# A change to a kernel

A Trainium2 kernel in raw Bass for eight cores. Each change is traced through the code before it is run; then its result is given, and at the end why.

## The inputs

From the reference program:

~~~python
kernel_name = 'mk_seq_postln_d1_jaxref_1024_f4db26'
def setup_inputs(seed: int = 0):
    np.random.seed(seed)
    _w = jnp.asarray
    def _L0_attn_setup():
        import jax, jax.numpy as jnp
        import numpy as np
        B, S, D, F = (4, 4096, 1024, 256)
        def _ln(x, g, b, eps=1e-05):
            m = x.mean(-1, keepdims=True)
            v = ((x - m) ** 2).mean(-1, keepdims=True)
            return (x - m) / jnp.sqrt(v + eps) * g + b
        key = jax.random.key(seed)
        ks = jax.random.split(key, 8)
        return {'x': jax.random.normal(ks[0], (B, S, D), jnp.float32), 'W_to': jax.random.normal(ks[1], (2 * F, D), jnp.float32) * 0.02, 'log_decay': jnp.zeros((F,), jnp.float32), 'frequencies': jax.random.normal(ks[2], (F,), jnp.float32) * 0.01, 'W_from': jax.random.normal(ks[3], (D, 2 * F), jnp.float32) * 0.02, 'ln1_g': jnp.ones((D,), jnp.float32), 'ln1_b': jnp.zeros((D,), jnp.float32), 'ln3_g': jnp.ones((D,), jnp.float32), 'ln3_b': jnp.zeros((D,), jnp.float32), 'W_ffn1': jax.random.normal(ks[4], (4 * D, D), jnp.float32) * 0.02, 'b_ffn1': jnp.zeros((4 * D,), jnp.float32), 'W_ffn2': jax.random.normal(ks[5], (D, 4 * D), jnp.float32) * 0.02, 'b_ffn2': jnp.zeros((D,), jnp.float32)}
    _L0_attn_in = _L0_attn_setup()
    def _L0_ffn_setup():
        import jax, jax.numpy as jnp
        import numpy as np
        E = 8
        H = 1024
        F = 1024
        K = 2
        B, T = (2, 1024)
        key = jax.random.key(seed)
        k1, k2, k3, k4 = jax.random.split(key, 4)
        return {'hidden_states': jax.random.normal(k1, (B, T, H), dtype=jnp.float32), 'router_weight': jax.random.normal(k2, (E, H), dtype=jnp.float32), 'gate_up_proj': jax.random.normal(k3, (E, 2 * F, H), dtype=jnp.float32), 'down_proj': jax.random.normal(k4, (E, H, F), dtype=jnp.float32)}
    _L0_ffn_in = _L0_ffn_setup()
    _d = {
        "L0_attn_x": _L0_attn_in["x"],
        "L0_attn_W_to": _L0_attn_in["W_to"],
        "L0_attn_log_decay": _L0_attn_in["log_decay"],
        "L0_attn_frequencies": _L0_attn_in["frequencies"],
        "L0_attn_W_from": _L0_attn_in["W_from"],
        "L0_attn_ln1_g": _L0_attn_in["ln1_g"],
        "L0_attn_ln1_b": _L0_attn_in["ln1_b"],
        "L0_attn_ln3_g": _L0_attn_in["ln3_g"],
        "L0_attn_ln3_b": _L0_attn_in["ln3_b"],
        "L0_attn_W_ffn1": _L0_attn_in["W_ffn1"],
        "L0_attn_b_ffn1": _L0_attn_in["b_ffn1"],
        "L0_attn_W_ffn2": _L0_attn_in["W_ffn2"],
        "L0_attn_b_ffn2": _L0_attn_in["b_ffn2"],
        "L0_ffn_router_weight": _L0_ffn_in["router_weight"],
        "L0_ffn_gate_up_proj": _L0_ffn_in["gate_up_proj"],
        "L0_ffn_down_proj": _L0_ffn_in["down_proj"],
    }
    _x0 = _d["L0_attn_x"]
    _d["L0_attn_x"] = jax.random.normal(jax.random.fold_in(jax.random.key(seed), 1), (8, 4096, 1024), dtype=_x0.dtype)
    del _x0
    return _d
~~~

## The kernel

This version passes the check below. Parts that the changes do not touch are left out, as marked.

~~~python
# ... lines 1 to 5 stand in the diff
from concourse.alu_op_type import AluOpType as OP
F32 = mybir.dt.float32
BF16 = mybir.dt.bfloat16
I32 = mybir.dt.int32
U32 = mybir.dt.uint32
AF = mybir.ActivationFunctionType
AX = mybir.AxisListType
D = 1024
S = 4096
T = 512
NT = S // T
KC = D // 128
FS = 256
DFF = 4096
NE = 8
# ... lines 21 to 27 stand in the diff
NR = 4
NFB = 6
def build():
    nc = bass.Bass("TRN2", target_bir_lowering=False)
    def din(name, shape):
        return nc.dram_tensor(name, shape, F32, kind="ExternalInput").ap()
    def scratch(name, shape, dt):
        return nc.dram_tensor(name, shape, dt, kind="Internal").ap()
    xin = din("xin", [NT, 4, 128, D])
    wto = din("wto", [128, KC * 512])
    wfr = din("wfr", [128, 4 * 1024])
    wff = din("wff", [16, 128, 4096])
    wrt = din("wrt", [128, KC * NE])
    wmo = din("wmo", [NE * 6 * 128, 4096])
    small = din("small", [128, 68])
    bf2 = din("bf2", [1, D])
# ... lines 44 to 51 stand in the diff
    def sem(name):
        return es.enter_context(nc.semaphore(name))
    with es:
        XR = [sb("XR%d" % b, [128, 4 * D]) for b in range(3)]
        X2 = sb("X2", [128, 4 * D])
        XNA = sb("XNA", [128, 4 * D], BF16)
        XNB = sb("XNB", [128, 4 * D], BF16)
        XTC = sb("XTC", [128, KC * T], BF16)
        XT3 = sb("XT3", [128, KC * T], BF16)
# ... lines 61 to 63 left out
        WFR = sb("WFR", [128, 4 * 1024], BF16)
        CF = sb("CF", [128, 2 * TBW])
        SF = sb("SF", [128, 2 * TBW])
        VR = sb("VR", [128, T])
        VI = sb("VI", [128, T])
        YR = sb("YR", [128, T])
        YI = sb("YI", [128, T])
        ZB = sb("ZB", [128, 4 * T], BF16)
        B2S = sb("B2S", [128, D])
        RT = sb("RT", [128, KC * NE], BF16)
        SMALL = sb("SMALL", [128, 68])
        ONESB = sb("ONESB", [128, 128], BF16)
        LT = sb("LT", [128, 128], BF16)
# ... lines 77 to 83 stand in the diff
        MV = sb("MV", [128, 8])
        VE = sb("VE", [128, 4])
        RS = sb("RS", [128, 4])
# ... lines 87 to 90 left out
        LGS = sb("LGS", [128, 32])
        MX = sb("MX", [128, 32])
        IX = sb("IX", [128, 32], U32)
        GAP = sb("GAP", [128, 4])
        TH = sb("TH", [128, 4])
# ... lines 96 to 102 left out
        SW = sb("SW", [128, 4])
        NSW = sb("NSW", [128, 4])
        RC = sb("RC", [128, 4])
        IDX = sb("IDX", [128, 8], I32)
        REC = sb("REC", [128, 8 * ENT])
# ... lines 108 to 110 left out
        LIDX = sb("LIDX", [128, NB], I32)
# ... lines 112 to 114 left out
        G1V, B1V, G3V, B3V = (SMALL[:, 8 * n:8 * n + 8] for n in range(4))
# ... lines 116 to 121 left out
        FB = [es.enter_context(nc.psum_tensor("FB%d" % n, [128, 512], F32)) for n in range(NFB)]
        CB = [es.enter_context(nc.psum_tensor("CB%d" % n, [128, 512], F32)) for n in range(2)]
        d_x = [sem("d_x%d" % b) for b in range(3)]
        d_small = sem("d_small")
        d_wts = sem("d_wts")
        d_slab = [sem("d_slab%d" % n) for n in range(NR)]
        d_cast = [sem("d_cast%d" % n) for n in range(NR)]
        d_scr = [sem("d_scr%d" % n) for n in range(NR)]
# ... lines 130 to 132 left out
        d_x1 = [sem("d_x1%d" % b) for b in range(3)]
# ... lines 134 to 136 left out
        s_seed = sem("s_seed")
        s_dec = sem("s_dec")
        v_n1 = sem("v_n1")
        t_t1 = sem("t_t1")
        s_t1 = sem("s_t1")
        t_sp = sem("t_sp")
# ... lines 143 to 150 left out
        t_f1 = sem("t_f1")
        s_gelu = sem("s_gelu")
        t_w2 = sem("t_w2")
# ... lines 154 to 159 stand in the diff
        s_lg = sem("s_lg")
        v_gap = sem("v_gap")
        s_th = sem("s_th")
        v_mask = sem("v_mask")
        t_rk = sem("t_rk")
        v_rk = sem("v_rk")
        v_idx = sem("v_idx")
# ... lines 167 to 177 stand in the diff
        s_silu = sem("s_silu")
        t_up = sem("t_up")
        v_h = sem("v_h")
# ... lines 181 to 183 left out
        def ch(buf, k, width=T):
            return buf[:, k * width:(k + 1) * width]
        def feat(buf, tb):
            return buf[:, tb * D:(tb + 1) * D]
        def field(buf, c):
            return buf[:].rearrange("p (r c) -> p r c", c=ENT)[:, :, c]
# ... lines 190 to 198 stand in the diff
                return None
            if p < 40 * NT:
                i, n = divmod(p, 40)
# ... lines 202 to 207 left out
        def front_uses(j, part_):
            return {"t1": [(s_t1, 4 * j + q + 1) for q in range(4)],
                    "sp0": [(v_prep, 2 * j + 1)] * 2, "sp1": [(v_prep, 2 * j + 2)] * 2,
                    "wf": [(v_x2, 8 * j + u + 1) for u in range(8)],
                    "t3": [(s_t3, 4 * j + q + 1) for q in range(4)]}[part_]
        def post_uses(i, part_):
            return {"t5": [(s_t5, 4 * i + q + 1) for q in range(4)], "lg": [(s_lg, i + 1)], "rk": [(v_rk, i + 1)]}[part_]
        first_use = {}
        def place(key, uses):
            first_use[key] = len(chain)
            chain.extend(uses)
# ... lines 219 to 236 stand in the diff
        def cbank(key, n=0):
            return CB[(first_use[key] + n) % 2]
        def cfree(key, n=0):
            u = first_use[key] + n - 2
# ... lines 241 to 243 left out
        def slab_done(u):
# ... lines 245 to 247 left out
            half, kr = divmod(n - 8, 4)
# ... lines 249 to 256 left out
        def _(E):
            for tb in range(4):
                E.dma_start(out=feat(XR[0], tb), in_=xin[0, tb]).then_inc(d_x[0], 16)
            E.wait_ge(v_far, 1)
            E.dma_start(out=lists.rearrange("(p r) c -> p (r c)", p=128), in_=G.bitcast(F32)[:, 0:(NE + 1) * REG // 128 * ENT]).then_inc(d_empty, 16)
            for j in (1, 2):
                for tb in range(4):
                    E.dma_start(out=feat(XR[j], tb), in_=xin[j, tb]).then_inc(d_x[j], 16)
            for i in range(NT):
                for n in range(16):
                    u = 16 * i + n
                    slot = ch(RING, u % NR, 4096)
                    if i == 0:
                        E.wait_ge(*slab_in(u))
                        E.dma_start(out=scr_ff[n], in_=slot).then_inc(d_scr[u % NR], 16)
                    else:
# ... lines 273 to 298 stand in the diff
            E.iota(out=TOK[:], pattern=[[128, 4]], base=0, channel_multiplier=1, allow_small_or_imprecise_dtypes=True)
# ... lines 300 to 305 stand in the diff
                        E.wait_ge(v_init, 2)
                    E.wait_ge(v_x2, 8 * j + 2 * tb + 2)
                    E.tensor_tensor(out=feat(XR[j % 3], tb), in0=feat(XR[j % 3], tb), in1=ch(X2, tb, D), op=OP.add)
                    E.drain()
                    E.tensor_tensor(out=feat(XR[j % 3], tb), in0=feat(XR[j % 3], tb), in1=B2S[:], op=OP.add).then_inc(g_res, 1)
            def scatter(i):
                E.wait_ge(v_idx, i + 1)
                for r in range(8):
                    E.indirect_dma_start(
                        out=lists, out_offset=bass.IndirectOffsetOnAxis(ap=IDX[:, r:r + 1], axis=0),
                        in_=ch(REC, r, ENT), in_offset=None).then_inc(d_list, 16)
# ... lines 317 to 326 left out
            last = E.to_reg(S - 1)
            def entries(b):
                E.indirect_dma_start(
                    out=ch(LIST, b, 4 * ENT), out_offset=None, in_=lists.rearrange("(q s) c -> q (s c)", s=4),
                    in_offset=bass.IndirectOffsetOnAxis(ap=LIDX[:, b:b + 1], axis=0)).then_inc(d_ent[b % 3], 16)
            def weights(b):
                for s in range(6):
                    u = 6 * b + s
                    if u >= NW_S:
                        E.wait_ge(*expert_done(u - NW_S))
                    E.indirect_dma_start(
# ... lines 338 to 398 stand in the diff
                    for k in (2 * q, 2 * q + 1):
                        for tb in range(4):
                            if k == 0:
                                E.wait_ge(ev, 4 * j + tb + 1)
                            mm = E.transpose(dst[:, (k % 2) * 512 + tb * 128:(k % 2) * 512 + tb * 128 + 128],
                                             src[:, tb * D + k * 128:tb * D + (k + 1) * 128], EYE[:])
                    mm.then_inc(t_sem, 1)
            def spectrum(j, c):
                key = ("sp%d" % c, j)
                for n, fc in enumerate((c, 2 + c)):
                    E.wait_ge(*cfree(key, n))
                    for k in range(KC):
                        if c == 0 and n == 0 and k % 2 == 0:
                            E.wait_ge(s_t1, 4 * j + k // 2 + 1)
                        mm = E.matmul(cbank(key, n)[:], WTO[:, k * 512 + fc * 128:k * 512 + (fc + 1) * 128], ch(XTC, k),
                                      start=(k == 0), stop=(k == KC - 1))
                    mm.then_inc(t_sp, 1)
            def mix(j, us):
                for u in us:
                    tb, half = divmod(u, 2)
                    if u == 0:
                        E.wait_ge(v_zb, 2 * j + 2)
                    E.wait_ge(*cfree(("wf", j), u))
# ... lines 422 to 425 left out
            def logits(i):
                E.wait_ge(*cfree(("lg", i)))
                pb = cbank(("lg", i))
                for tb in range(4):
                    for k in range(KC):
                        if tb == 0 and k % 2 == 0:
                            E.wait_ge(s_t5, 4 * i + k // 2 + 1)
                        mm = E.matmul(pb[:, tb * 8:(tb + 1) * 8], XTC[:, k * T + tb * 128:k * T + (tb + 1) * 128],
                                      RT[:, k * 8:(k + 1) * 8], start=(k == 0), stop=(k == KC - 1))
                mm.then_inc(t_lg, 1)
            def ranks(i):
                E.wait_ge(*cfree(("rk", i)))
                E.wait_ge(v_mask, i + 1)
                pb = cbank(("rk", i))
                E.matmul(pb[:, 0:32], LT[:], MASK[:], start=True, stop=False)
                E.matmul(pb[:, 0:32], ONESB[:], PALL[:, 0:32], start=False, stop=True).then_inc(t_rk, 1)
            E.wait_ge(v_init, 1)
            turn(v_n1, "t1", XNB, 0, t_t1)
            E.wait_ge(d_wts, 48)
# ... lines 445 to 448 left out
            for i in range(NT):
                for fr in range(8):
# ... lines 451 to 453 left out
                    for fc4 in range(4):
# ... lines 455 to 457 left out
                        for k in range(KC):
                            if fr == 0 and fc4 == 0 and k % 2 == 0:
                                E.wait_ge(s_t3, 4 * i + k // 2 + 1)
# ... lines 461 to 490 stand in the diff
                                mm = E.matmul(FB[g % NFB][:], G[:, fc * T + tb * 128:fc * T + (tb + 1) * 128],
                                              slot[:, jx * 512:(jx + 1) * 512], start=(fc == 0), stop=(fc == 31))
                                if fc == 31:
# ... lines 494 to 505 stand in the diff
            ranks(NT - 1)
# ... lines 507 to 516 stand in the diff
                        E.wait_ge(*cfree(("tb", b), q))
# ... lines 518 to 525 stand in the diff
            turn_block(0)
            for b in range(NB):
                for fc in range(8):
# ... lines 529 to 543 left out
                for m in range(8):
                    s, half = divmod(m, 2)
# ... lines 546 to 557 left out
        def _(E):
            E.dma_start(out=SMALL[:], in_=small).then_inc(d_small, 16)
            E.dma_start(out=B2S[:], in_=bf2.broadcast_to((128, D))).then_inc(d_small, 16)
            E.wait_ge(d_small, 32)
            E.activation(out=DEC[:], in_=LDV, func=AF.Sigmoid).then_inc(s_dec, 1)
            E.activation(out=FRV, in_=FRV, func=AF.Tanh)
            E.drain()
            E.wait_ge(v_init, 1)
# ... lines 566 to 573 stand in the diff
                        E.activation(out=ch(dst, q, 2 * T), in_=src[:], func=AF.Copy).then_inc(s_sem, 1)
                    else:
                        k = 2 * q
                        E.activation(out=ch(dst, k), in_=src[:, 0:512], func=AF.Identity, scale=gv[:, k:k + 1], bias=bv[:, k:k + 1])
                        E.activation(out=ch(dst, k + 1), in_=src[:, 512:1024], func=AF.Identity,
# ... lines 579 to 587 stand in the diff
            E.wait_ge(d_empty, 16)
            for i in range(NT):
                for fr in range(8):
                    for fc4 in range(4):
                        fc = 4 * fr + fc4
# ... lines 593 to 638 stand in the diff
                    g = 40 * NT + 24 * b + 2 * fc
                    E.wait_ge(t_gate, 8 * b + fc + 1)
# ... lines 641 to 648 stand in the diff
        def _(E):
            E.memset(ONESB[:], 1.0)
# ... lines 651 to 653 left out
            E.memset(G.bitcast(I32)[:, 0:(NE + 1) * REG // 128 * ENT], FAR).then_inc(v_far, 1)
# ... lines 655 to 658 left out
            E.tensor_scalar(out=EYE[:], in0=YR[:, 0:128], scalar1=0.0, scalar2=None, op0=OP.is_equal).then_inc(v_init, 1)
            E.wait_ge(d_small, 32)
            E.tensor_scalar(out=SMALL[:, 0:16], in0=SMALL[:, 0:16], scalar1=0.1, scalar2=None, op0=OP.mult)
            E.tensor_scalar(out=B2S[:], in0=B2S[:], scalar1=0.1, scalar2=None, op0=OP.mult).then_inc(v_init, 1)
# ... lines 663 to 681 left out
            def norm(dst, src, tb):
                return E.tensor_scalar(out=dst, in0=src, scalar1=MV[:, 2 * tb:2 * tb + 1], scalar2=RS[:, tb:tb + 1],
                                       op0=OP.subtract, op1=OP.mult)
            def ln1(j):
                E.wait_ge(d_x[j % 3], 64 * (j // 3 + 1))
                for tb in range(4):
                    stats(tb, feat(XR[j % 3], tb))
                E.drain()
                rstd()
                if j:
                    E.wait_ge(t_t1, 4 * j)
                for tb in range(4):
                    norm(ch(XNB, tb, D), feat(XR[j % 3], tb), tb).then_inc(v_n1, 1)
                E.drain()
# ... lines 696 to 698 left out
            def prep(j, c):
                ur, ui = cbank(("sp%d" % c, j), 0)[:], cbank(("sp%d" % c, j), 1)[:]
                cos, sin = CF[:, c * TBW:c * TBW + T], SF[:, c * TBW:c * TBW + T]
                E.wait_ge(t_sp, 4 * j + 2 * c + 2)
                E.tensor_tensor(out=VR[:], in0=ur, in1=cos, op=OP.mult)
                E.tensor_tensor(out=YR[:], in0=ui, in1=sin, op=OP.mult)
                E.tensor_tensor(out=VI[:], in0=ui, in1=cos, op=OP.mult)
                E.tensor_tensor(out=YI[:], in0=ur, in1=sin, op=OP.mult).then_inc(v_prep, 1)
                E.drain()
                E.tensor_tensor(out=VR[:], in0=VR[:], in1=YR[:], op=OP.add)
                E.tensor_tensor(out=VI[:], in0=VI[:], in1=YI[:], op=OP.subtract)
                E.drain()
            def scan(j, c):
# ... lines 712 to 729 left out
                E.tensor_scalar(out=STI[:, c:c + 1], in0=VI[:, T - 1:T], scalar1=10.0, scalar2=-10.0, op0=OP.min, op1=OP.max).then_inc(v_zb, 1)
                E.drain()
            def mixed(j):
                if j:
                    E.wait_ge(g_res, 4 * j)
                for u in range(8):
                    tb, half = divmod(u, 2)
                    E.wait_ge(t_wf, 8 * j + u + 1)
                    E.scalar_tensor_tensor(out=X2[:, u * 512:(u + 1) * 512], in0=cbank(("wf", j), u)[:], scalar=0.1,
                                           in1=feat(XR[j % 3], tb)[:, half * 512:(half + 1) * 512], op0=OP.mult, op1=OP.add).then_inc(v_x2, 1)
                E.drain()
            def ln3(j):
                for tb in range(4):
                    stats(tb, ch(X2, tb, D))
                E.drain()
# ... lines 745 to 750 stand in the diff
            def out2(i, half):
                for tb in range(4):
                    n = 4 * half + tb
                    if half == 0:
                        E.wait_ge(g_res, 4 * i + tb + 1)
                    E.wait_ge(t_f2, 8 * i + n + 1)
                    xh = feat(XR[i % 3], tb)[:, half * 512:(half + 1) * 512]
                    E.scalar_tensor_tensor(out=xh, in0=FB[(40 * i + 32 + n) % NFB][:], scalar=0.1, in1=xh, op0=OP.mult, op1=OP.add).then_inc(v_u, 1)
                E.drain()
            def ln5(i):
                for tb in range(4):
                    stats(tb, feat(XR[i % 3], tb))
                E.drain()
                rstd()
# ... lines 765 to 772 stand in the diff
            def choose(i):
                E.wait_ge(s_lg, i + 1)
                for tb in range(4):
                    E.max(out=ch(MX, tb, 8), in_=ch(LGS, tb, 8))
# ... lines 777 to 779 left out
                if i:
                    E.wait_ge(s_th, i)
                E.tensor_tensor(out=GAP[:], in0=v3(MX)[:, :, 1], in1=v3(MX)[:, :, 0], op=OP.subtract).then_inc(v_gap, 1)
# ... lines 783 to 794 left out
                E.tensor_tensor(out=PALL[:, 32:40], in0=ch(PALL, 3, 8), in1=ch(MASK, 3, 8), op=OP.add).then_inc(v_mask, 1)
                E.drain()
            def locate(i):
                E.wait_ge(t_rk, i + 1)
                E.tensor_tensor(out=RKS[:], in0=cbank(("rk", i))[:, 0:32], in1=E432[:], op=OP.add).then_inc(v_rk, 1)
# ... lines 800 to 806 left out
                tok = RC[:]
                E.tensor_scalar(out=tok, in0=TOK[:], scalar1=float(T * i), scalar2=None, op0=OP.add)
                E.tensor_tensor(out=SW[:], in0=S01[:, 0:4], in1=S01[:, 4:8], op=OP.is_gt)
                E.drain()
                E.tensor_scalar(out=NSW[:], in0=SW[:], scalar1=-1.0, scalar2=1.0, op0=OP.mult, op1=OP.add)
                E.wait_ge(s_th, i + 1)
# ... lines 813 to 875 stand in the diff
            locate(NT - 1)
            CNT, NBE, END = (VR[:, 8 * n:8 * n + 8] for n in range(3))
            ONE8 = VR[:, 32:40]
            A, C = (t[:, 0:NB * 8].rearrange("p (b e) -> p b e", e=8) for t in (YR, YI))
# ... lines 880 to 885 left out
            E.wait_ge(t_cnt, 1)
# ... lines 887 to 905 left out
            E.scalar_tensor_tensor(out=EB, in0=EB, scalar=float(REG // 4), in1=SBK, op0=OP.mult, op1=OP.add)
            E.drain()
            E.tensor_scalar(out=LIDX[:], in0=EB, scalar1=TOK[:, 0:1], scalar2=None, op0=OP.add)
            E.tensor_tensor(out=WIDX[:].rearrange("p (b s) -> p b s", s=6), in0=EW.unsqueeze(-1).broadcast_to((128, NB, 6)),
# ... lines 910 to 916 stand in the diff
                E.tensor_tensor(out=ME[:], in0=MV[:].rearrange("p (t c) -> p t c", c=2)[:, :, 0], in1=hv, op=OP.mult)
                E.drain()
                E.tensor_scalar(out=RS[:], in0=RS[:], scalar1=1.0, scalar2=None, op0=OP.add)
                E.drain()
            def finish(b, s):
                E.tensor_scalar(out=feat(XR[b % 3], s), in0=feat(XR[b % 3], s), scalar1=ME[:, s:s + 1], scalar2=RS[:, s:s + 1],
                                op0=OP.subtract, op1=OP.mult).then_inc(v_fin, 1)
            for b in range(NB):
                E.wait_ge(d_ent[b % 3], 16 * (b // 3 + 1))
                for fc in range(8):
                    g = 40 * NT + 24 * b + 2 * fc + 1
                    E.wait_ge(t_up, 8 * b + fc + 1)
                    E.wait_ge(s_silu, 8 * b + fc + 1)
                    E.tensor_tensor(out=ch(HB, fc), in0=FB[g % NFB][:], in1=ch(SG, fc), op=OP.mult).then_inc(v_h, 1)
# ... lines 931 to 939 left out
                for m in range(8):
                    s, half = divmod(m, 2)
# ... lines 942 to 948 stand in the diff
                        stats(s, feat(XR[b % 3], s))
            scales(NB - 1)
# ... lines 951 to 973 left out
    for half in range(2):
# ... lines 975 to 986 left out
        "wfr": C(tiles(f(L0_attn_W_from).T)),
        "wff": C(np.stack(ff)),
        "wrt": C(tiles(f(L0_ffn_router_weight).T)),
# ... lines 990 to 997 left out
~~~

## The check

Each version is built for the chip and then run in the instruction-level simulator with its race detector on. The run must end, and the outputs must be finite and agree with the reference within bounds. A version can fail by a data race, a semaphore race, a deadlock, NaN or inf, wrong values, a read of memory that it has not written, or a refusal by the build. The simulator fills memory that was never written with NaN and refuses most reads of bytes that still belong to an earlier tile. The race detector takes semaphore waits and drains, with what follows from them, as order. Queue order serves between TensorE's matmuls and transposes, except in the row-tile case below; on another engine it does not order a compute instruction's write after an earlier compute instruction's read, whatever the distance. It also counts as data races, when nothing orders them, two engines on one PSUM bank and 32-partition quadrant, reads included; two matmuls from different row tiles of one tiling mode into one bank and quadrant; and two Pool instructions in which different Q7 cores both read or both write the same 16 partitions, the cores being counted from each operand's start partition. A wait on an engine's compute instruction covers its earlier compute instructions. Most reads of SBUF or PSUM bytes last written under another tensor's name are refused, padding included.

## Change 1, to the kernel above

~~~diff
--- before.py
+++ after.py
@@ -1,5 +1,6 @@
 import numpy as np
 from contextlib import ExitStack
+from itertools import product
 import concourse.bass as bass
 import concourse.mybir as mybir
 from concourse.bass_utils import run_bass_kernel_spmd
@@ -21,7 +22,7 @@
 EPS = 1e-5
 TBW = 514
 REG = S
-ENT = 8
+ENT = 4
 BLK = 512
 NB = (2 * S - NE) // BLK + NE
 FAR = 1 << 20
@@ -44,8 +45,7 @@
     out = nc.dram_tensor("out", [S, D], F32, kind="ExternalOutput").ap()
     scr_ff = scratch("scr_ff", [16, 128, 4096], BF16)
     lists = scratch("lists", [(NE + 1) * REG, ENT], F32)
-    x1d = scratch("x1d", [S, D], F32)
-    part = scratch("part", [S, D], F32)
+    x1b = scratch("x1b", [S, D], BF16)
     es = ExitStack()
     def sb(name, shape, dt=F32):
         return es.enter_context(nc.sbuf_tensor(name, shape, dt))
@@ -77,7 +77,7 @@
         EYE = sb("EYE", [128, 128], BF16)
         DEC = sb("DEC", [128, 2])
         PI2 = sb("PI2", [128, 1])
-        CM1 = sb("CM1", [128, 2])
+        CM1 = sb("CM1", [128, 4])
         STR = sb("STR", [128, 2])
         STI = sb("STI", [128, 2])
         BN = sb("BN", [128, 4 * 12])
@@ -154,6 +154,8 @@
         t_f2 = sem("t_f2")
         v_u = sem("v_u")
         v_n5 = sem("v_n5")
+        v_x1 = sem("v_x1")
+        d_xb = sem("d_xb")
         t_t5 = sem("t_t5")
         s_t5 = sem("s_t5")
         t_lg = sem("t_lg")
@@ -167,11 +169,9 @@
         t_cnt = sem("t_cnt")
         v_tab = sem("v_tab")
         d_w = [sem("d_w%d" % n) for n in range(NW_S)]
-        d_row = [sem("d_row%d" % b) for b in range(3)]
+        d_row = [sem("d_row%d" % b) for b in range(2)]
         d_base = [sem("d_base%d" % b) for b in range(3)]
-        d_part = [sem("d_part%d" % b) for b in range(3)]
         d_out = [sem("d_out%d" % b) for b in range(3)]
-        s_xb = sem("s_xb")
         t_tb = sem("t_tb")
         s_tb = sem("s_tb")
         t_gate = sem("t_gate")
@@ -190,9 +190,13 @@
         def entry(b, c, s=None):
             v = field(LIST, c)[:, 4 * b:4 * b + 4]
             return v if s is None else v[:, s:s + 1]
-        def token(b, c, s):
-            n = (4 * b + s) * ENT + c
+        def token(b, s):
+            n = (4 * b + s) * ENT
             return LIST.bitcast(I32)[:, n:n + 1]
+        def xb(b):
+            return XNA if b % 2 else XNB
+        def xt(b):
+            return XT3 if b % 2 else XTC
         def ffn_free(g):
             p = g - NFB
             if p < 0:
@@ -219,18 +223,15 @@
         for name in ("t1", "sp0", "sp1", "wf", "t3"):
             place((name, 0), front_uses(0, name))
         for i in range(NT + 1):
+            if i + 1 < NT:
+                for name in ("t1", "sp0", "sp1"):
+                    place((name, i + 1), front_uses(i + 1, name))
             if i:
-                place(("t5", i - 1), post_uses(i - 1, "t5"))
-                place(("lg", i - 1), post_uses(i - 1, "lg"))
+                for name in ("t5", "lg", "rk"):
+                    place((name, i - 1), post_uses(i - 1, name))
             if i + 1 < NT:
-                place(("t1", i + 1), front_uses(i + 1, "t1"))
-                place(("sp0", i + 1), front_uses(i + 1, "sp0"))
-            if i:
-                place(("rk", i - 1), post_uses(i - 1, "rk"))
-            if i + 1 < NT:
-                place(("sp1", i + 1), front_uses(i + 1, "sp1"))
-                place(("wf", i + 1), front_uses(i + 1, "wf"))
-                place(("t3", i + 1), front_uses(i + 1, "t3"))
+                for name in ("wf", "t3"):
+                    place((name, i + 1), front_uses(i + 1, name))
         place(("cnt", 0), [(v_tab, 1)])
         for b in range(NB):
             place(("tb", b), [(s_tb, 4 * b + q + 1) for q in range(4)])
@@ -273,26 +274,21 @@
                         E.wait_ge(*slab_done(u - NR))
                         E.wait_ge(d_scr[n % NR], 16 * (n // NR + 1))
                         E.dma_start(out=slot, in_=scr_ff[n]).then_inc(d_slab[u % NR], 16)
-                    if n == 13 and i >= 1 and i + 2 < NT:
+                    if n == 11 and i >= 1 and i + 2 < NT:
                         j = i + 2
-                        E.wait_ge(d_x1[(i - 1) % 3], 32 * ((i - 1) // 3 + 1))
+                        E.wait_ge(d_x1[(i - 1) % 3], 16 * ((i - 1) // 3 + 1))
                         for tb in range(4):
                             E.dma_start(out=feat(XR[j % 3], tb), in_=xin[j, tb]).then_inc(d_x[j % 3], 16)
             for b in range(NB - 3, NB):
                 E.wait_ge(d_out[b % 3], 64 * (b // 3 + 1))
-                E.wait_ge(d_part[b % 3], 64 * (b // 3 + 1))
         @block.gpsimd
         def _(E):
             E.dma_start(out=WTO[:], in_=wto).then_inc(d_wts, 16)
-            E.dma_start(out=WFR[:], in_=wfr).then_inc(d_wts, 16)
-            E.dma_start(out=RT[:], in_=wrt).then_inc(d_wts, 16)
             def slab(n):
                 if n >= NR:
                     E.wait_ge(*slab_done(n - NR))
                     E.wait_ge(d_scr[n % NR], 16 * (n // NR))
                 E.dma_start(out=ch(RING, n % NR, 4096), in_=wff[n]).then_inc(d_cast[n % NR], 16)
-            for n in range(NR):
-                slab(n)
             E.iota(out=YR[:, 0:128], pattern=[[1, 128]], base=0, channel_multiplier=-1, allow_small_or_imprecise_dtypes=True)
             E.iota(out=IO32[:], pattern=[[0, 4], [1, 8]], base=0, channel_multiplier=0, allow_small_or_imprecise_dtypes=True)
             E.iota(out=E432[:], pattern=[[0, 4], [REG, 8]], base=0, channel_multiplier=0, allow_small_or_imprecise_dtypes=True)
@@ -300,6 +296,11 @@
             E.iota(out=BI[:], pattern=[[1, NB]], base=0, channel_multiplier=0, allow_small_or_imprecise_dtypes=True)
             E.iota(out=J64[:], pattern=[[0, 8], [BLK, 8]], base=0, channel_multiplier=0, allow_small_or_imprecise_dtypes=True)
             E.iota(out=PW[:], pattern=[[128, 6]], base=0, channel_multiplier=1, allow_small_or_imprecise_dtypes=True).then_inc(g_iota, 1)
+            E.wait_ge(d_x[0], 64)
+            E.dma_start(out=WFR[:], in_=wfr).then_inc(d_wts, 16)
+            E.dma_start(out=RT[:], in_=wrt).then_inc(d_wts, 16)
+            for n in range(NR):
+                slab(n)
             def residual(j):
                 for tb in range(4):
                     if tb == 0 and j == 0:
@@ -338,61 +339,56 @@
                         out=WSLOT[u % NW_S], out_offset=None, in_=wmo,
                         in_offset=bass.IndirectOffsetOnAxis(ap=WIDX[:, u:u + 1], axis=0)).then_inc(d_w[u % NW_S], 16)
             def rows(b):
-                if b >= 3:
-                    E.wait_ge(d_out[b % 3], 64 * (b // 3))
-                    E.wait_ge(d_part[b % 3], 64 * (b // 3))
                 E.wait_ge(d_ent[b % 3], 16 * (b // 3 + 1))
+                if b >= 2:
+                    E.wait_ge(t_tb, 4 * (b - 1))
                 for s in range(4):
                     E.indirect_dma_start(
-                        out=feat(XR[b % 3], s), out_offset=None, in_=x1d,
-                        in_offset=bass.IndirectOffsetOnAxis(ap=token(b, 0, s), axis=0),
-                        bounds_check=last, oob_is_err=False).then_inc(d_row[b % 3], 16)
+                        out=ch(xb(b), s, D), out_offset=None, in_=x1b,
+                        in_offset=bass.IndirectOffsetOnAxis(ap=token(b, s), axis=0),
+                        bounds_check=last, oob_is_err=False).then_inc(d_row[b % 2], 16)
             def bases(b):
-                E.wait_ge(s_xb, 4 * b + 4)
                 if b:
-                    E.wait_ge(d_part[(b - 1) % 3], 64 * ((b - 1) // 3 + 1))
+                    E.wait_ge(d_out[(b - 1) % 3], 64 * ((b - 1) // 3 + 1))
                 for s in range(4):
                     E.indirect_dma_start(
-                        out=feat(XR[b % 3], s), out_offset=None, in_=part,
-                        in_offset=bass.IndirectOffsetOnAxis(ap=token(b, 2, s), axis=0),
+                        out=feat(XR[b % 3], s), out_offset=None, in_=out,
+                        in_offset=bass.IndirectOffsetOnAxis(ap=token(b, s), axis=0),
                         bounds_check=last, oob_is_err=False).then_inc(d_base[b % 3], 16)
             def store(b):
                 for s in range(4):
                     E.wait_ge(v_fin, 4 * b + s + 1)
                     E.indirect_dma_start(
-                        out=part, out_offset=bass.IndirectOffsetOnAxis(ap=token(b, 1, s), axis=0),
-                        in_=feat(XR[b % 3], s), in_offset=None,
-                        bounds_check=last, oob_is_err=False).then_inc(d_part[b % 3], 16)
-                    E.indirect_dma_start(
-                        out=out, out_offset=bass.IndirectOffsetOnAxis(ap=token(b, 2, s), axis=0),
+                        out=out, out_offset=bass.IndirectOffsetOnAxis(ap=token(b, s), axis=0),
                         in_=feat(XR[b % 3], s), in_offset=None,
                         bounds_check=last, oob_is_err=False).then_inc(d_out[b % 3], 16)
             E.wait_ge(v_tab, 1)
             E.wait_ge(d_list, 128 * NT)
             entries(0)
             entries(1)
+            E.wait_ge(d_xb, 16 * NT)
+            rows(0)
             for i in range(NT - 3, NT):
-                E.wait_ge(d_x1[i % 3], 32 * (i // 3 + 1))
-            rows(0)
+                E.wait_ge(d_x1[i % 3], 16 * ((i // 3) + 1))
             weights(0)
+            bases(0)
             rows(1)
             entries(2)
-            bases(0)
             for b in range(NB):
                 if b:
                     store(b - 1)
+                    bases(b)
                     if b + 1 < NB:
                         rows(b + 1)
                     if b + 2 < NB:
                         entries(b + 2)
-                    bases(b)
                 if b + 1 < NB:
                     weights(b + 1)
             store(NB - 1)
         @block.tensor
         def _(E):
-            def turn(ev, key, src, j, t_sem, key_n=0):
-                for q in range(4):
+            def turn(ev, key, src, j, t_sem, qs=range(4)):
+                for q in qs:
                     if cfree((key, j), q):
                         E.wait_ge(*cfree((key, j), q))
                     dst = cbank((key, j), q).bitcast(BF16)
@@ -461,30 +457,28 @@
                             mm = E.matmul(FB[g % NFB][:], slot[:, k * 512 + fc4 * 128:k * 512 + (fc4 + 1) * 128], ch(XT3, k),
                                           start=(k == 0), stop=(k == KC - 1))
                         mm.then_inc(t_f1, 1)
-                    if fr == 1 and i:
-                        turn(v_n5, "t5", XNA, i - 1, t_t5)
-                    if fr == 2:
+                        if i + 1 < NT:
+                            if fr < 2 and fc4 % 2 == 0:
+                                turn(v_n1, "t1", XNB, i + 1, t_t1, [2 * fr + fc4 // 2])
+                            if fr == 2 and fc4 == 0:
+                                spectrum(i + 1, 0)
+                            if fr == 3 and fc4 == 3:
+                                spectrum(i + 1, 1)
                         if i:
-                            logits(i - 1)
-                        if i + 1 < NT:
-                            turn(v_n1, "t1", XNB, i + 1, t_t1)
-                    if fr == 3 and i + 1 < NT:
-                        spectrum(i + 1, 0)
-                    if fr == 4:
-                        if i:
-                            ranks(i - 1)
-                        if i + 1 < NT:
-                            spectrum(i + 1, 1)
+                            if fr in (5, 6) and fc4 % 2 == 0:
+                                turn(v_n5, "t5", XNA, i - 1, t_t5, [2 * (fr - 5) + fc4 // 2])
+                            if fr == 7 and fc4 == 0:
+                                logits(i - 1)
                 for half in range(2):
                     for kr in range(4):
                         u = 16 * i + 8 + half * 4 + kr
                         E.wait_ge(*slab_in(u))
                         slot = ch(RING, u % NR, 4096)
-                        for jx in range(8):
+                        for tbs, jx in product(((0, 1), (2, 3)), range(8)) if kr == 0 else product((range(4),), range(8)):
                             fc = kr * 8 + jx
                             if half == 0:
                                 E.wait_ge(s_gelu, 32 * i + fc + 1)
-                            for tb in range(4):
+                            for tb in tbs:
                                 g = 40 * i + 32 + 4 * half + tb
                                 if fc == 0:
                                     E.wait_ge(*ffn_free(g))
@@ -494,12 +488,14 @@
                                     mm.then_inc(t_f2, 1)
                         if kr < 3:
                             mm.then_inc(t_w2, 1)
+                        if half == 0 and kr == 0 and i:
+                            ranks(i - 1)
                         if i + 1 < NT:
                             if half == 0 and kr == 1:
                                 mix(i + 1, range(4))
                             if half == 0 and kr == 2:
                                 mix(i + 1, range(4, 8))
-                            if half == 1 and kr == 1:
+                            if half == 1 and kr == 2:
                                 turn(v_n3, "t3", XNA, i + 1, t_t3)
             turn(v_n5, "t5", XNA, NT - 1, t_t5)
             logits(NT - 1)
@@ -507,10 +503,6 @@
             E.wait_ge(*cfree(("cnt", 0)))
             E.wait_ge(v_rk, NT)
             E.matmul(cbank(("cnt", 0))[:, 0:8], ONESB[:], PALL[:, 32:40], start=True, stop=True).then_inc(t_cnt, 1)
-            def xb(b):
-                return XNA if b % 2 else XNB
-            def xt(b):
-                return XT3 if b % 2 else XTC
             def turn_block(b):
                 for q in range(4):
                     if cfree(("tb", b), q):
@@ -518,8 +510,8 @@
                     dst = cbank(("tb", b), q).bitcast(BF16)
                     for k in (2 * q, 2 * q + 1):
                         for s in range(4):
-                            if k == 0:
-                                E.wait_ge(s_xb, 4 * b + s + 1)
+                            if q == 0 and k == 0 and s == 0:
+                                E.wait_ge(d_row[b % 2], 64 * (b // 2 + 1))
                             mm = E.transpose(dst[:, (k % 2) * 512 + s * 128:(k % 2) * 512 + s * 128 + 128],
                                              xb(b)[:, s * D + k * 128:s * D + (k + 1) * 128], EYE[:])
                     mm.then_inc(t_tb, 1)
@@ -566,8 +558,8 @@
             for c in range(2):
                 E.activation(out=CF[:, c * TBW + 1:c * TBW + 2], in_=FRV[:, c:c + 1], func=AF.Sin, scale=0.1, bias=PI2[:]).then_inc(s_seed, 1)
                 E.activation(out=SF[:, c * TBW + 1:c * TBW + 2], in_=FRV[:, c:c + 1], func=AF.Sin, scale=0.1).then_inc(s_seed, 1)
-            def put(key, j, dst, t_sem, s_sem, gv=None, bv=None):
-                for q in range(4):
+            def put(key, j, dst, t_sem, s_sem, gv=None, bv=None, qs=range(4)):
+                for q in qs:
                     src = cbank((key, j), q).bitcast(BF16)
                     E.wait_ge(t_sem, 4 * j + q + 1)
                     if gv is None:
@@ -579,9 +571,11 @@
                                      scale=gv[:, k + 1:k + 2], bias=bv[:, k + 1:k + 2]).then_inc(s_sem, 1)
             def keep(i):
                 E.wait_ge(v_n5, 4 * i + 4)
-                for home in (x1d, part):
-                    E.dma_start(out=home[T * i:T * i + T].rearrange("(t p) d -> p t d", p=128),
-                                in_=XR[i % 3][:].rearrange("p (t d) -> p t d", d=D)).then_inc(d_x1[i % 3], 16)
+                E.dma_start(out=x1b[T * i:T * i + T].rearrange("(t p) d -> p t d", p=128),
+                            in_=XNA[:].rearrange("p (t d) -> p t d", d=D)).then_inc(d_xb, 16)
+                E.wait_ge(v_x1, i + 1)
+                E.dma_start(out=out[T * i:T * i + T].rearrange("(t p) d -> p t d", p=128),
+                            in_=XR[i % 3][:].rearrange("p (t d) -> p t d", d=D)).then_inc(d_x1[i % 3], 16)
             E.wait_ge(v_init, 2)
             put("t1", 0, XTC, t_t1, s_t1, G1V, B1V)
             put("t3", 0, XT3, t_t3, s_t3, G3V, B3V)
@@ -593,46 +587,36 @@
                         g = 40 * i + fc
                         E.wait_ge(t_f1, 32 * i + fc + 1)
                         E.activation(out=ch(G, fc), in_=FB[g % NFB][:], func=AF.Gelu, bias=BHV[:, fc:fc + 1]).then_inc(s_gelu, 1)
-                    if fr == 1 and i:
-                        put("t5", i - 1, XTC, t_t5, s_t5)
-                    if fr == 2:
+                        if i + 1 < NT and fr < 2 and fc4 % 2 == 0:
+                            put("t1", i + 1, XTC, t_t1, s_t1, G1V, B1V, [2 * fr + fc4 // 2])
                         if i:
-                            E.wait_ge(t_lg, i)
-                            E.activation(out=LGS[:], in_=cbank(("lg", i - 1))[:, 0:32], func=AF.Copy).then_inc(s_lg, 1)
-                        if i + 1 < NT:
-                            put("t1", i + 1, XTC, t_t1, s_t1, G1V, B1V)
-                    if fr == 3 and i:
-                        E.wait_ge(v_gap, i)
-                        E.activation(out=TH[:], in_=GAP[:], func=AF.Tanh, scale=0.5).then_inc(s_th, 1)
-                        keep(i - 1)
+                            if fr == 2 and fc4 == 3:
+                                keep(i - 1)
+                            if fr in (5, 6) and fc4 % 2 == 0:
+                                if i + 1 < NT and fr == 5 and fc4 == 0:
+                                    E.wait_ge(t_sp, 4 * i + 8)
+                                put("t5", i - 1, XTC, t_t5, s_t5, qs=[2 * (fr - 5) + fc4 // 2])
+                            if fr == 7 and fc4 == 1:
+                                E.wait_ge(t_lg, i)
+                                E.activation(out=LGS[:], in_=cbank(("lg", i - 1))[:, 0:32], func=AF.Copy).then_inc(s_lg, 1)
+                if i:
+                    E.wait_ge(v_gap, i)
+                    E.activation(out=TH[:], in_=GAP[:], func=AF.Tanh, scale=0.5).then_inc(s_th, 1)
                 if i + 1 < NT:
                     E.wait_ge(t_f1, 32 * i + 32)
                     put("t3", i + 1, XT3, t_t3, s_t3, G3V, B3V)
+            keep(NT - 1)
             put("t5", NT - 1, XTC, t_t5, s_t5)
             E.wait_ge(t_lg, NT)
             E.activation(out=LGS[:], in_=cbank(("lg", NT - 1))[:, 0:32], func=AF.Copy).then_inc(s_lg, 1)
             E.wait_ge(v_gap, NT)
             E.activation(out=TH[:], in_=GAP[:], func=AF.Tanh, scale=0.5).then_inc(s_th, 1)
-            keep(NT - 1)
-            def xb(b):
-                return XNA if b % 2 else XNB
-            def xt(b):
-                return XT3 if b % 2 else XTC
-            def narrow(b):
-                if b >= 2:
-                    E.wait_ge(t_tb, 4 * (b - 1))
-                else:
-                    E.wait_ge(t_cnt, 1)
-                E.wait_ge(d_row[b % 3], 64 * (b // 3 + 1))
-                for s in range(4):
-                    E.activation(out=ch(xb(b), s, D), in_=feat(XR[b % 3], s), func=AF.Copy).then_inc(s_xb, 1)
             def put_block(b):
                 if b >= 2:
                     E.wait_ge(t_up, 8 * (b - 1))
                 for q in range(4):
                     E.wait_ge(t_tb, 4 * b + q + 1)
                     E.activation(out=ch(xt(b), q, 2 * T), in_=cbank(("tb", b), q).bitcast(BF16)[:], func=AF.Copy).then_inc(s_tb, 1)
-            narrow(0)
             put_block(0)
             for b in range(NB):
                 for fc in range(8):
@@ -641,8 +625,6 @@
                     if b:
                         E.wait_ge(v_h, 8 * (b - 1) + fc + 1)
                     E.activation(out=ch(SG, fc), in_=FB[g % NFB][:], func=AF.Silu).then_inc(s_silu, 1)
-                    if fc == 4 and b + 1 < NB:
-                        narrow(b + 1)
                 if b + 1 < NB:
                     put_block(b + 1)
         @block.vector
@@ -745,6 +727,7 @@
                 rstd()
                 if j > 1:
                     E.wait_ge(t_t5, 4 * (j - 1))
+                    E.wait_ge(d_xb, 16 * (j - 1))
                 for tb in range(4):
                     norm(ch(XNA, tb, D), ch(X2, tb, D), tb).then_inc(v_n3, 1)
                 E.drain()
@@ -765,8 +748,10 @@
                 if i + 1 < NT:
                     E.wait_ge(t_t3, 4 * (i + 2))
                 for tb in range(4):
-                    norm(ch(XNA, tb, D), feat(XR[i % 3], tb), tb)
-                    norm(feat(XR[i % 3], tb), feat(XR[i % 3], tb), tb).then_inc(v_n5, 1)
+                    norm(ch(XNA, tb, D), feat(XR[i % 3], tb), tb).then_inc(v_n5, 1)
+                for tb in range(4):
+                    nm = norm(feat(XR[i % 3], tb), feat(XR[i % 3], tb), tb)
+                nm.then_inc(v_x1, 1)
                 E.drain()
             def v3(buf):
                 return buf[:].rearrange("p (t c) -> p t c", t=4)
@@ -813,63 +798,62 @@
                 if i:
                     E.wait_ge(d_list, 128 * i)
                 E.drain()
-                for k, (hi, lo, sign) in enumerate(((SW, NSW, -0.5), (NSW, SW, 0.5))):
+                for k, (hi, sign) in enumerate(((SW, -0.5), (NSW, 0.5))):
                     E.tensor_copy(out=IDX[:, 4 * k:4 * k + 4], in_=S01[:, 4 * k:4 * k + 4])
-                    rec, reci = REC[:, 32 * k:32 * k + 32], REC.bitcast(I32)[:, 32 * k:32 * k + 32]
-                    rec, reci = (v.rearrange("p (t c) -> p t c", c=ENT) for v in (rec, reci))
+                    rec, reci = (v[:, 4 * ENT * k:4 * ENT * (k + 1)].rearrange("p (t c) -> p t c", c=ENT) for v in (REC, REC.bitcast(I32)))
                     E.tensor_copy(out=reci[:, :, 0], in_=tok)
-                    E.scalar_tensor_tensor(out=reci[:, :, 1], in0=hi[:], scalar=float(FAR), in1=tok, op0=OP.mult, op1=OP.add)
-                    E.scalar_tensor_tensor(out=reci[:, :, 2], in0=lo[:], scalar=float(FAR), in1=tok, op0=OP.mult, op1=OP.add)
-                    E.tensor_scalar(out=rec[:, :, 3], in0=TH[:], scalar1=sign, scalar2=0.5, op0=OP.mult, op1=OP.add)
-                    E.tensor_copy(out=rec[:, :, 4], in_=hi[:])
+                    E.tensor_scalar(out=rec[:, :, 1], in0=TH[:], scalar1=sign, scalar2=0.5, op0=OP.mult, op1=OP.add)
+                    E.tensor_copy(out=rec[:, :, 2], in_=hi[:])
                 E.drain()
                 E.nop().then_inc(v_idx, 1)
-            for c in range(2):
-                E.memset(CF[:, c * TBW:c * TBW + 1], 1.0)
-                E.memset(SF[:, c * TBW:c * TBW + 1], 0.0)
+            cf, sf = (v[:].rearrange("p (c n) -> p c n", c=2) for v in (CF, SF))
+            pr, pi = (v[:].rearrange("p (c n) -> p c n", c=2) for v in (YR, YI))
+            cm, sm = CM1[:, 0:2].unsqueeze(-1), CM1[:, 2:4].unsqueeze(-1)
+            E.memset(cf[:, :, 0:1], 1.0)
+            E.memset(sf[:, :, 0:1], 0.0)
+            E.wait_ge(s_seed, 4)
+            E.drain()
+            K = 2
+            while K < T + 1:
+                n = min(K - 1, T + 1 - K)
+                E.tensor_copy(out=cm, in_=cf[:, :, K - 1:K])
+                E.tensor_copy(out=sm, in_=sf[:, :, K - 1:K])
+                E.drain()
+                cb, sb_ = (v.broadcast_to((128, 2, n)) for v in (cm, sm))
+                E.tensor_tensor(out=cf[:, :, K:K + n], in0=cf[:, :, 1:1 + n], in1=cb, op=OP.mult)
+                E.tensor_tensor(out=pr[:, :, 0:n], in0=sf[:, :, 1:1 + n], in1=sb_, op=OP.mult)
+                E.tensor_tensor(out=pi[:, :, 0:n], in0=cf[:, :, 1:1 + n], in1=sb_, op=OP.mult)
+                E.tensor_tensor(out=sf[:, :, K:K + n], in0=sf[:, :, 1:1 + n], in1=cb, op=OP.mult)
+                E.drain()
+                E.tensor_tensor(out=cf[:, :, K:K + n], in0=cf[:, :, K:K + n], in1=pr[:, :, 0:n], op=OP.subtract)
+                E.tensor_tensor(out=sf[:, :, K:K + n], in0=sf[:, :, K:K + n], in1=pi[:, :, 0:n], op=OP.add)
+                E.drain()
+                K += n
             ln1(0)
-            E.wait_ge(s_seed, 4)
-            for c in range(2):
-                cf, sf = CF[:, c * TBW:(c + 1) * TBW], SF[:, c * TBW:(c + 1) * TBW]
-                K = 2
-                while K < T + 1:
-                    n = min(K - 1, T + 1 - K)
-                    E.tensor_copy(out=CM1[:, 0:1], in_=cf[:, K - 1:K])
-                    E.tensor_copy(out=CM1[:, 1:2], in_=sf[:, K - 1:K])
-                    E.drain()
-                    E.tensor_scalar(out=cf[:, K:K + n], in0=cf[:, 1:1 + n], scalar1=CM1[:, 0:1], scalar2=None, op0=OP.mult)
-                    E.tensor_scalar(out=YR[:, 0:n], in0=sf[:, 1:1 + n], scalar1=CM1[:, 1:2], scalar2=None, op0=OP.mult)
-                    E.tensor_scalar(out=sf[:, K:K + n], in0=sf[:, 1:1 + n], scalar1=CM1[:, 0:1], scalar2=None, op0=OP.mult)
-                    E.tensor_scalar(out=YI[:, 0:n], in0=cf[:, 1:1 + n], scalar1=CM1[:, 1:2], scalar2=None, op0=OP.mult)
-                    E.drain()
-                    E.tensor_tensor(out=cf[:, K:K + n], in0=cf[:, K:K + n], in1=YR[:, 0:n], op=OP.subtract)
-                    E.tensor_tensor(out=sf[:, K:K + n], in0=sf[:, K:K + n], in1=YI[:, 0:n], op=OP.add)
-                    E.drain()
-                    K += n
             E.wait_ge(s_dec, 1)
             for c in range(2):
                 prep(0, c)
                 scan(0, c)
             mixed(0)
             ln3(0)
+            ln1(1)
             for i in range(NT):
                 if i:
                     ln5(i - 1)
                 if i + 1 < NT:
-                    ln1(i + 1)
+                    for c in range(2):
+                        prep(i + 1, c)
+                        scan(i + 1, c)
                 if i:
                     choose(i - 1)
-                if i + 1 < NT:
-                    prep(i + 1, 0)
-                    scan(i + 1, 0)
-                if i:
                     locate(i - 1)
                 if i + 1 < NT:
-                    prep(i + 1, 1)
-                    scan(i + 1, 1)
                     mixed(i + 1)
+                out2(i, 0)
+                if i + 1 < NT:
                     ln3(i + 1)
-                out2(i, 0)
+                if i + 2 < NT:
+                    ln1(i + 2)
                 out2(i, 1)
             ln5(NT - 1)
             choose(NT - 1)
@@ -910,7 +894,7 @@
                             in1=PW[:].unsqueeze(1).broadcast_to((128, NB, 6)), op=OP.add).then_inc(v_tab, 1)
             E.drain()
             def scales(b):
-                hv = entry(b, 4)
+                hv = entry(b, 2)
                 E.drain()
                 rstd()
                 E.scalar_tensor_tensor(out=RS[:], in0=RS[:], scalar=-1.0, in1=hv, op0=OP.add, op1=OP.mult)
@@ -942,7 +926,7 @@
                     g = 40 * NT + 24 * b + 16 + m
                     xh = feat(XR[b % 3], s)[:, half * 512:(half + 1) * 512]
                     E.wait_ge(t_dn, 8 * b + m + 1)
-                    E.scalar_tensor_tensor(out=xh, in0=FB[g % NFB][:], scalar=entry(b, 3, s), in1=xh,
+                    E.scalar_tensor_tensor(out=xh, in0=FB[g % NFB][:], scalar=entry(b, 1, s), in1=xh,
                                            op0=OP.mult, op1=OP.add).then_inc(v_y, 1)
                     if half:
                         E.drain()
~~~

### Trace

1. Hunks in order.
 - `product` import; `ENT` 8→4, so `REC`, `LIST` and `lists` shrink.
 - `x1d`/`part` become `x1b` (BF16), with `out` used as the base.
 - `CM1` widens to 4 columns.
 - Semaphores: `v_x1` and `d_xb` are added, `d_row` has 2, `d_part` and `s_xb` go. `token` always reads column 0; `xb`/`xt` move up.
 - The CB chain is reordered: t1, sp0, sp1, t5, lg, rk, wf, t3.
 - Sync: the xin prefetch moves to n == 11 and its `d_x1` count is halved.
 - Pool: WFR, RT and slabs are issued later; `rows` gathers bf16 into XNA/XNB; `bases`/`store` work on `out`.
 - Tensor: t1, sp, t5, lg, rk and t3 move; the `kr == 0` loop splits by tb.
 - Scalar: `put` takes `qs`, `keep` stores XNA and XR, `narrow` goes.
 - Vector: `ln3` gains a `d_xb` wait, `ln5` is split, the records shrink, the tables are built for both c at once, and the main loop is reordered.

2. CB order. For tile i, TensorE issues t1(i+1) at fr 0-1, sp0 at fr 2, sp1 at fr 3, t5(i-1) at fr 5-6, lg at fr 7, rk after half 0 kr 0, wf at kr 1 and 2, and t3 at half 1 kr 2. The chain places t1, sp0, sp1, then t5, lg, rk, then wf, t3. These agree for i = 0 (no post parts), for a middle tile, and for i = 7 (post parts only). After the loop t5(7), lg(7), rk(7) match the iteration i = NT of the chain.

3. Does the vector order deadlock against this? At i = 3 vector runs ln5(2), prep/scan(4), choose(2), locate(2), mixed(4), out2(3,0), ln3(4), ln1(5), out2(3,1). choose needs `s_lg`, from fr 7. locate needs `t_rk`, from half 0 kr 0, whose FB banks at offsets 32-35 reuse those of offsets 26-29, freed by gelu. `s_th` follows the gelus on ScalarE and needs only `v_gap`. Half 1 needs out2(3,0), which precedes ln3. t3 at half 1 kr 2 needs `v_n3`, which does not need out2(3,1). ln1(5) needs the load issued after slab n == 11; that waits on `slab_done` of n = 7 and on `d_x1` of keep(2), issued by ScalarE at fr 2. No cycle appears in the printed lines; the Pool loop body is partly left out.

4. XTC. `put("t5")` overwrites what the spectrum reads; `E.wait_ge(t_sp, 4 * i + 8)` is exactly spectrum(i+1) complete. t1(i+1) overwrites what logits(i-2) reads; the earlier `E.wait_ge(t_lg, i)` in the previous tile closes it. The last tile has no spectrum in front.

5. Tables. The sequence K = 2, 3, 5, 9, ..., 129, 257 has n at most 256. `pr` and `pi` halve 512 columns into 2×256, so n = 256 fits; K ends at 513 of 514. `cm`/`sm` occupy CM1 0:2 and 2:4. Drains separate the stages, and `s_seed` 4 covers ScalarE's four seeds.

6. Records. Fields 0, 1, 2 are token, weight, hi; the readers use `entry(b, 1, s)` and `entry(b, 2)`, so the indices match. Column 3 of REC is written by no printed line; columns 5-7 were likewise unwritten by the printed old lines, and lines 651-653 and 655-658 are left out, so its initialisation cannot be decided here. No printed compute instruction reads column 3; `scatter`'s DMAs read it with the rest of `REC`.

7. The expert phase. `rows(0)` writes XNB after `d_xb` 16·8 = 128. `rows(1)` writes XNA: keep(7) is covered by that same wait, and the t5(7) transposes by `v_tab`, which follows `t_cnt`, a later TensorE instruction. For b ≥ 2, `t_tb` 4(b-1) covers the readers of block b-2. `bases(0)` reads `out` after all of the last `d_x1` counts; `bases(b)` waits for the previous store of `out`. These close.

8. XNA in the main phase. The new reader is in keep(i): `E.dma_start(out=x1b[T * i:T * i + T]` ... `in_=XNA[:]` ... `.then_inc(d_xb, 16)`. Writers are ln3(j) and ln5(i). Which writer waits for the DMA to finish reading?
 - Tile 1: ln5(0) writes XNA, keep(0) reads it, and ln3(2) waits `d_xb` 16·1. Closed.
 - Tile 4: ln5(3), keep(3), then ln3(5) waits 16·4 = 64, which is keep(0..3). Closed, and ln5(4) in the next tile comes after that wait.
 - Tile 6: ln5(5), keep(5), ln3(7) waits 16·6 = 96. Closed.
 - Tile 7, the last: ln5(6) writes XNA and ScalarE issues keep(6) at fr 2, fc4 3. `if i + 1 < NT: ln3(i + 1)` is false, so no wait for 112 is issued by VectorE. Then comes `ln5(NT - 1)`, whose `norm(ch(XNA, tb, D), feat(XR[i % 3], tb), tb)` writes all of XNA. Its sole printed wait, `if i + 1 < NT: E.wait_ge(t_t3, ...)`, is also skipped.

9. Could another wait imply keep(6) complete? `d_xb` is a new name, so the left-out unchanged lines cannot wait on it. The printed waits are ln3's, at most 96, and Pool's `E.wait_ge(d_xb, 16 * NT)`, after the loop. Pool's last one needs keep(7), which itself waits for `v_n5` of ln5(7), so it comes after the write in question. keep(6)'s second DMA, on `d_x1[0]`, is a separate transfer reading XR. Even its completion would be waited on only in Sync for i + 2 < NT (i - 1 at most 4) or in Pool after the loop.

10. Indirect orders. choose(6) waits `s_lg` 7, which covers the t5(6) transposes of XNA. ScalarE issued keep(6) before that activation, so VectorE knows the DMA was issued, but not that it has read XNA. The Trainium skill's DMA page says that the ordering available is the completion semaphore at its full increment, with data moved by 16 engines that finish independently. out2(7) waits `g_res` and `t_f2`, neither of which follows from `d_xb`. So keep(6)'s read and ln5(7)'s write of XNA are unordered.

11. Remaining places. In `ln3(1)` the `j > 1` guard is harmless: no keep precedes it. `ln5`'s separate `v_x1` orders the XR store after all four in-place norms. `d_xb` increments are not concurrent for tiles up to 6, since ln5(i+1) follows ln3's wait. At the end keep(7) may overlap keep(6), but the only later wait asks for the full 128, so that sum is unambiguous.

12. Weighing. The bank chain, the tables and the expert phase close on the printed lines. One fault stands: at the last tile the guard that protects XNA from the `x1b` store lives inside ln3, which does not run there, so ln5(7) overwrites XNA with no wait on keep(6)'s DMA. In time the DMA probably finishes long before, so values would likely be right, but the race detector goes by order, and none exists on any schedule. The forecast is a data race on XNA between the Activation-queue DMA read and the VectorE write.

Verdict before the run: it fails with a data race (chance of passing: 6 in 100).

### Result

The version failed with a data race.

~~~text
RaceCondition: Single-core race (core 0)
WRITE(XNA) without proper synchronization with prior op READ(XNA) that updates d_xb to 112, but this WRITE only waited on d_xb >= 96. The prior op is SDMA packets on HWDGE queue of Activation (qActDynamicHW) engines 0,1,2,3,4,5,6,7,8,9,10,11,12,13,14,15 (#14 on engine 0).
Prior Instruction I-15359 : ACT DMACopy out=[dt.bfloat16@x1b_set+3145728:[[1024, 128], [131072, 4], [1, 1024]]] in=[dt.bfloat16@XNA_set:[[4096, 128], [1024, 4], [1, 1024]]] queue=qActDynamicHW mode=Copy oob_is_err=True cce_op=AluOpType.bypass single_packet=False ant_dge_precooked=True  update:S[d_xb]+=16
Current Instruction I-18558 : DVE TensorScalarPtr out=[dt.bfloat16@XNA_set:[[4096, 128], [1, 1024]]] in=[dt.float32@XR1_set:[[4096, 128], [1, 1024]], dt.float32@MV_set:[[8, 128], [1, 1]], dt.float32@RS_set:[[4, 128], [1, 1]]] op0=AluOpType.subtract reverse0=False op1=AluOpType.mult reverse1=False apply_transpose=False is_tensor_scalar_addr=False is_scalar_tensor_tensor=False is_tensor_tensor_scan=False negate_second_output=False  update:S[v_n5]++1
~~~

## Trying a fix

Step 8 found it. The read that brings `d_xb` to 112 is `keep(6)`'s `x1b` DMA; the racing write is `ln5(7)`'s first `norm` into `XNA`; the 96 is `ln3(7)`'s wait. `ln5(7)` needs its own wait for 112, since no `ln3` precedes it.

~~~diff
--- before.py
+++ after.py
@@ -748,4 +748,6 @@
                 if i + 1 < NT:
                     E.wait_ge(t_t3, 4 * (i + 2))
+                else:
+                    E.wait_ge(d_xb, 16 * i)
                 for tb in range(4):
                     norm(ch(XNA, tb, D), feat(XR[i % 3], tb), tb).then_inc(v_n5, 1)
~~~

At i = 7 the new branch waits for 16 * 7 = 112, the full count of `keep(0)` to `keep(6)`. Only `keep(7)` can raise it further, and it first needs `v_n5` of `ln5(7)`, so neither a cycle nor an ambiguous count arises. Earlier tiles keep `ln3`'s waits. No space is added. The remaining risk is a fault in the expert phase or in left-out lines that this race hid. Chance of passing: 84 in 100.

The patched version passed the check.

The run confirms that the wait for 112 closes the race; the patched version was not run on a chip. It cures the fault. With it, `ln5(7)` cannot write XNA until `keep(6)`'s `x1b` copy is done; that is the order that was missing, and no correct order is given up. The wait could also stand in the main code just before `ln5(NT - 1)`. "no `ln3` precedes it" is false: `ln3(7)` does, in tile 6, but none runs in tile 7.

## Why change 1 failed

The Trainium skill's DMA page gives the rule: only the full completion count shows that a DMA is done. The same `norm` write of XNA, without its `then_inc`, stands in the passing kernel, where `keep` copied only XR to `x1d` and `part`, so XNA had no DMA reader. A chip has no other order here either: a copy not yet finished could store some of tile 7's rows as tile 6's. It was likely done by then; not run.

The trace in hindsight. Step 8 decided it by running tiles 1, 4, 6 and 7 by hand, the last one included. Steps 9 and 10 ruled out the other waits on `d_xb` and the indirect orders through `s_lg`, `g_res` and `t_f2`; the race report agrees.

Step 6 left the initialisation of REC column 3 open because lines are left out, and step 3 noted that part of the Pool loop is unprinted. The patched version keeps both places as they were, so this check met no fault there.

To carry over. When a change adds a DMA that reads a buffer reused on each loop trip, check that every later compute instruction that writes it is ordered after the DMA's full completion count, by its own wait or by one it follows, especially on the last trip, where a guarded call that carried the wait does not run.
